# A change to a kernel

A Trainium2 kernel in raw Bass for eight cores. Each change is traced through the code before it is run; then its result is given, and at the end why.

## The inputs

The reference program's inputs, by name, type and shape, before any split over the cores:

~~~text
x: float32 [16, 256, 128]
ctx_512: float32 [16, 1601, 64]
g_xattn: float32 [1]
g_ffn: float32 [1]
L0_xattn_Wk: float32 [128, 128]
L0_xattn_bk: float32 [128]
L0_xattn_Wq: float32 [128, 128]
L0_xattn_bq: float32 [128]
L0_xattn_Wv: float32 [128, 128]
L0_xattn_bv: float32 [128]
L0_xattn_Wck: float32 [64, 128]
L0_xattn_bck: float32 [128]
L0_xattn_Wcq: float32 [128, 128]
L0_xattn_bcq: float32 [128]
L0_xattn_Wcv: float32 [64, 128]
L0_xattn_bcv: float32 [128]
L0_xattn_Wp: float32 [128, 128]
L0_xattn_bp: float32 [128]
L0_ffn_rw1: float32 [128, 512]
L0_ffn_rb1: float32 [512]
L0_ffn_rw2: float32 [512, 8]
L0_ffn_rb2: float32 [8]
L0_ffn_w1: float32 [8, 128, 512]
L0_ffn_b1: float32 [8, 512]
L0_ffn_w2: float32 [8, 512, 128]
L0_ffn_b2: float32 [8, 128]
~~~

## The kernel

This version passes the check below. Parts that the changes do not touch are left out, as marked.

~~~python
from contextlib import ExitStack
import concourse.bass as bass
from concourse import mybir
from concourse.alu_op_type import AluOpType as ALU
F32 = mybir.dt.float32
F32R = mybir.dt.float32r
BF16 = mybir.dt.bfloat16
U32 = mybir.dt.uint32
ACT = mybir.ActivationFunctionType
AX_X = mybir.AxisListType.X
CORES = 8
P = 128
T = 256
C = 128
H = 16
D = C // H
GROUP = 4
GROUPS = H // GROUP
HEAD_ROWS = 4 * D
SHIFT, SHIFT_STEP = 3, 16
HALF = P // 2
HEAD_AT = (0, 2, 1, 3)
VW = D + 1
PAIR = 2
EPS = 1e-5
NEG = -1.0e37
DMA = 16
LEAD = 3
EARLY = 9
WARM_UP = 24
CROSS, SELF = 0, 1
def join_stats(nc, dve, stats, joined, mean, var_eps, joined_1, joined_2, eps_done, count):
    nc.vector.tensor_tensor(joined[:, :, 0:2], stats[:, :, 1:3], stats[:, :, 4:6], ALU.add)
    nc.vector.tensor_tensor(joined[:, :, 2], stats[:, :, 1], stats[:, :, 4], ALU.subtract).then_inc(joined_1, 1)
    dve.wait_ge(joined_1, count)
    nc.vector.tensor_scalar(mean, joined[:, :, 0], 0.5, None, ALU.mult)
    nc.vector.tensor_scalar(joined[:, :, 3], joined[:, :, 1], 1.0 / C, EPS, ALU.mult, ALU.add)
    nc.vector.scalar_tensor_tensor(joined[:, :, 4], joined[:, :, 2], 0.25, joined[:, :, 2], ALU.mult,
                                   ALU.mult).then_inc(joined_2, 1)
    dve.wait_ge(joined_2, count)
    nc.vector.tensor_tensor(var_eps, joined[:, :, 3], joined[:, :, 4], ALU.add).then_inc(eps_done, 1)
def layer(nc, x, ctx_t, w, k_rows, gate_rows, out):
    B = x.shape[0]
    CK, TC = ctx_t.shape[1:]
    NCH = -(-TC // P)
    TAIL = TC - (NCH - 1) * P
    KEYS = T + TC
    KW = T + NCH * P
    STEPS = (NCH - 1) // PAIR + 2
    assert (NCH - 1) % PAIR == 0
    NG = B * GROUPS
    ALL = NG * STEPS
    QUARTERS = 4
    QW = TC // QUARTERS
    LAST_W = TC - (QUARTERS - 1) * QW
    LAST_W += LAST_W % 2
    assert QW % 2 == 0 and LAST_W <= 512
    SCALE = float(D) ** -0.5
    BANKS = 3
    SUB = B * T // P
    E, HID = w["ffn_w"].shape[0], w["rw1"].shape[1]
    M, NE = HID // P, E + 1
    HALVED = 2
    WIDE_FROM = GROUP * (ALL - 10)
    SMALL_BANK = BANKS + 1
    def score_bank(number):
        if number >= WIDE_FROM:
            return (number - WIDE_FROM) % (BANKS + 1)
        s, k = divmod(number, GROUP)
        if k < BANKS:
            return k
        done, d = divmod(s - 1, STEPS)
        small = d in (1, STEPS - LEAD) or (done, d) in ((GROUPS, 2), (GROUPS, 3), (GROUPS + 1, 3), (GROUPS + 1, 4))
        return 0 if small else SMALL_BANK
    def bank_before(number):
        before = number - 1
        while score_bank(before) != score_bank(number):
            before -= 1
        return before
    def hidden_no(e, m, b):
        return b * HALVED * M + e * M + m if e < HALVED else B * HALVED * M + (e - HALVED) * M + m
    def parts_no(e, m, b):
        return b * M + m if e == 1 else B * M + (e - HALVED) * M + m
    UNITS = [("cross", qt, i, kc) for pair in (HEAD_AT[0:2], HEAD_AT[2:4]) for qt in range(2) for kc in range(QUARTERS) for i in pair]
    UNITS += [("self", qt, i, 0) for qt in range(2) for i in (0, 2)]
    NU = len(UNITS)
    FIRST_UNIT_OF = {UNITS.index(("cross", 0, i, 0)): k for k, i in enumerate(HEAD_AT)}
    def half_of(i):
        return slice(i // 2 * HALF, (i // 2 + 1) * HALF)
    UNITS_AHEAD = [5, 3, 4, 5, 4, 5, 5, 5]
    assert len(UNITS_AHEAD) == STEPS and sum(UNITS_AHEAD) == NU
    QSLOTS = 3
    def ahead(s):
        n, pos = divmod(s + LEAD, STEPS)
        if n == 0:
            first, last = (EARLY + (NU - EARLY) * t // (STEPS - LEAD) for t in (s, s + 1))
        else:
            first, last = sum(UNITS_AHEAD[:pos]), sum(UNITS_AHEAD[:pos + 1])
        return n + 1, list(range(first, last))
    with ExitStack() as ctx:
        def sb(name, shape, dt=F32):
            return ctx.enter_context(nc.sbuf_tensor(name, shape, dt))
        def psum(name, shape):
            return ctx.enter_context(nc.psum_tensor(name, shape, F32))
        def sem(name):
            return ctx.enter_context(nc.semaphore(name))
        wc = sb("wc", [P, 2 * C])
        wa = sb("wa", [P, w["wa"].shape[1]])
        wb = sb("wb", [P, w["wb"].shape[1]])
        wq, wk, wcq, bias = wa[:, 0:C], wa[:, C:2 * C], wa[:, 2 * C:3 * C], wa[:, 3 * C:3 * C + 3]
        wv, wp, bv_row, bp_row, gate_in = wb[:, 0:C], wb[:, C:2 * C], wb[:, 2 * C:3 * C], wb[:, 3 * C:4 * C], wb[:, 4 * C:4 * C + 1]
        gate, bp_gated = sb("gate", [P, 1]), sb("bp_gated", [P, C])
        ident_b = sb("ident_b", [P, P], BF16)
# ... lines 114 to 128 left out
        LAST_ROWS = slice(CK - 1, P)
        assert (CK - 1) % 32 == 0
        k_parts = sb("k_parts", [P, 2, KEYS])
        q_parts = sb("q_parts", [P, B, 2, 2, T], F32R)
        kx = sb("kx", [P, GROUPS, KW], F32R)
        KEY_PARTS, QUERY_PARTS = (0, 0, 1), (0, 1, 0)
        q = [sb(f"q{n}", [P, GROUP, 2, T], F32R) for n in range(QSLOTS)]
        v = [sb(f"v{b}", [P, NCH + 2, H, VW]) for b in range(B)]
        max_x, max_s = sb("max_x", [P, GROUP, 2, QUARTERS]), sb("max_s", [P, GROUP, 2])
        neg_max = sb("neg_max", [P, GROUP, 2, 2])
        shift = sb("shift", [P, GROUP * 36], F32R)
        shift_t = sb("shift_t", [P, P], F32R)
        q_rows, head_mask = sb("q_rows", [P, 2, T], F32R), sb("head_mask", [P, GROUP])
        probs = sb("probs", [P, 2, GROUP, PAIR * T])
        y_raw = xn[:, :, :].rearrange("p (s t) c -> p s (t c)", s=2)
        y_rec, y_scaled_sb = sb("y_rec", [P, 4 * GROUP]), sb("y_scaled_sb", [P, 4 * GROUP, D])
        y_tok, y_t = sb("y_tok", [P, B, 2, C]), sb("y_t", [P, T])
        w_raw = ctx_in[:, 0:w["ffn_w"].shape[2]]
        ps_s = psum("ps_s", [P, BANKS, 512])
        ps_a = psum("ps_a", [P, BANKS, 512])
        ps_y = psum("ps_y", [P, 2, T])
        ps_m = psum("ps_m", [P, 512])
        k_flat = k_parts[:, :, :].rearrange("p a n -> p (a n)")
# ... lines 152 to 158 left out
        TR, HW = B * T, M * B * T
        def carve(flat, *widths):
            edges = [sum(widths[:k]) for k in range(len(widths) + 1)]
            assert edges[-1] <= flat.shape[1]
            return [flat[:, a:b] for a, b in zip(edges, edges[1:])]
        def by_m(flat):
            return flat.rearrange("p (m t) -> p m t", t=TR)
# ... lines 166 to 183 left out
        RING_H, RING_O = BANKS, BANKS
# ... lines 185 to 210 left out
        scores_ready, exp_done, pv_done = sem("scores_ready"), sem("exp_done"), sem("pv_done")
# ... lines 212 to 237 left out
        NCK = -(-TC // 512)
        NCV = -(-NCH // 4)
        LATER_COLS = [slice(0, T)] + [slice(T + n * 512, T + min((n + 1) * 512, TC)) for n in range(NCK)]
        LATER_AT = [2, 8, 11, 14, 16]
        assert len(LATER_AT) == len(LATER_COLS)
        CV_BANK = NCV + len(LATER_COLS)
        FIRST_ADDED_AT = [(4, 1), (4, 3), (5, 1)]
        CV_AT = list(range(18, 30))
        ROUTER_STEPS = [ALL - 5, ALL - 4]
        block = ctx.enter_context(nc.Block())
        @block.sync
        def _(sp):
            def load_later_keys(g):
                rows = slice(g * GROUP * D, (g + 1) * GROUP * D)
                for a, part in enumerate(KEY_PARTS):
                    sp.dma_start(kx[a:P:4, g, 0:KEYS].bitcast(F32), k_rows[rows, part, :]).then_inc(kx_in[g], DMA)
            def load_keys(g, cols, done):
                rows = slice(g * GROUP * D, (g + 1) * GROUP * D)
                for a, part in enumerate(KEY_PARTS):
                    if done is kx_in[0] and a == 2 and cols.start == T:
                        sp.wait_ge(ck_lo, NCK)
                    if a == 0:
                        sp.wait_ge(ones_set, g + 1)
                    sp.dma_start(kx[a:P:4, g, cols].bitcast(F32), k_parts[rows, part, cols]).then_inc(done, DMA)
            def load_query_rows(n, kinds, done):
                b, g = divmod(n, GROUPS)
                rows = slice(g * GROUP * D, (g + 1) * GROUP * D)
                for a, part in enumerate(QUERY_PARTS):
                    sp.dma_start(q_rows[a:P:4, kinds, :].bitcast(F32), q_parts[rows, b, part, kinds, :].bitcast(F32)).then_inc(done, DMA)
            def load_queries(n):
                sp.wait_ge(spread_done, n)
                if n == 1:
                    sp.wait_ge(first_spread, GROUP)
                if n == GROUPS:
                    sp.wait_ge(later_lo, 1)
                load_query_rows(n, slice(0, 2), rows_in)
            def store_shift(n):
                sp.wait_ge(shift_t_done, n + 1)
                dst = q[n % QSLOTS][SHIFT:P:SHIFT_STEP, :, :, :].bitcast(F32).rearrange("p i s n -> p (i s n)")
                sp.dma_start(dst, shift_t[:, :].bitcast(F32)).then_inc(shift_in, DMA)
            def load_weights(e):
                if e == 0:
                    sp.wait_ge(ck_ps, B * NCK)
                    sp.wait_ge(cv_ps, B * NCV)
                else:
                    sp.wait_ge(w_split, e)
                src = w["rw1"] if e == 0 else w["ffn_w"][e - 1]
                sp.dma_start(w_raw[:, 0:src.shape[1]], src).then_inc(w_loaded, DMA)
# ... lines 286 to 303 left out
            load_keys(0, slice(0, T), first_own_in)
            load_keys(1, slice(0, KEYS), kx_in[1])
            load_queries(1)
            for n, cols in enumerate(LATER_COLS):
# ... lines 308 to 310 left out
            for g in range(2, GROUPS):
                load_keys(g, slice(0, KEYS), kx_in[g])
            load_queries(2)
            load_weights(0)
            for n in range(1, NG):
                store_shift(n)
                if n == 2:
                    sp.wait_ge(later_k_stored, len(LATER_COLS) * DMA)
                if 2 <= n <= GROUPS + 1:
                    sp.wait_ge(scores_ready, GROUP * STEPS * (n - 1))
                    load_later_keys(n - 2)
                if n + 2 < NG:
                    load_queries(n + 2)
                load_weights(n)
            for e in range(NG, NE):
                load_weights(e)
            sp.wait_ge(gates_t_done, 1)
# ... lines 328 to 338 left out
        def _(pe):
            read_by = {}
            def after_read(bank, reader, count):
                if bank in read_by:
                    pe.wait_ge(*read_by[bank])
                read_by[bank] = (reader, count)
            def score_bank_free(s, k):
                number = GROUP * s + k
                if number < BANKS:
                    pe.wait_ge(*read_by["s", number])
                elif score_bank(number) == SMALL_BANK:
                    after_read("m", exp_done, number + 1)
                elif number == WIDE_FROM + BANKS:
                    pe.wait_ge(unit_reduced, NU * NG)
                else:
                    pe.wait_ge(exp_done, bank_before(number) + 1)
            def scores(s, first):
                n, d = divmod(s, STEPS)
                g, pair = n % GROUPS, HEAD_AT[first:first + 2]
                for k in (first, first + 1):
                    score_bank_free(s, k)
                if d == 0 and first == 0:
                    if n < GROUPS:
                        pe.wait_ge(pads_set, 1)
                    pe.wait_ge(shift_in, (n + 1) * DMA)
                out = [score_banks[score_bank(GROUP * s + k)] for k in (first, first + 1)]
                q_k = [q[n % QSLOTS][half_of(i), i, :, :] for i in pair]
                k_k = [kx[half_of(i), g, :] for i in pair]
                if d < STEPS - 2:
                    for c in range(PAIR):
                        k0 = T + (PAIR * d + c) * P
                        for j in range(2):
                            mm = pe.matmul(out[j][:, c * T:(c + 1) * T], k_k[j][:, k0:k0 + P], q_k[j][:, CROSS, :], start=True, stop=True)
                            if c == PAIR - 1:
                                mm.then_inc(scores_ready, 1)
                else:
                    own, at = (0, T) if d == STEPS - 2 else (1, 0)
                    if own == 0:
                        for j in range(2):
                            pe.matmul(out[j][:, 0:T], k_k[j][:, KW - P:KW], q_k[j][:, CROSS, :], start=True, stop=True)
                    for j in range(2):
                        pe.matmul(out[j][:, at:at + T - own * P], k_k[j][:, own * P:(own + 1) * P], q_k[j][:, SELF, own * P:T],
                                  start=True, stop=True).then_inc(scores_ready, 1)
            def unit(n, u):
                b, g = divmod(n, GROUPS)
                number = NU * n + u
                if n == 0:
                    if u == 0:
                        pe.wait_ge(kx_in[0], 3 * DMA)
                    if u in FIRST_UNIT_OF:
                        pe.wait_ge(first_spread, FIRST_UNIT_OF[u] + 1)
                    if u == NU - GROUP:
                        pe.wait_ge(first_own_in, 3 * DMA)
                        pe.wait_ge(spread_done, 1)
                        pe.wait_ge(mask_set, 1)
                elif u == 0:
                    pe.wait_ge(kx_in[g], (b + 1) * 3 * DMA)
                    pe.wait_ge(spread_done, n + 1)
                if number < BANKS:
                    pe.wait_ge(*read_by["a", number])
                else:
                    pe.wait_ge(unit_reduced, number - BANKS + 1)
                kind, qt, i, kc = UNITS[u]
                out, q_n = ps_a[:, number % BANKS, :], q[n % QSLOTS]
                if kind == "cross":
                    width, k0 = (QW, T + kc * QW) if kc < QUARTERS - 1 else (LAST_W, KEYS - LAST_W)
                    mm = pe.matmul(out[:, 0:width], q_n[half_of(i), i, CROSS, qt * P:(qt + 1) * P], kx[half_of(i), g, k0:k0 + width],
                                   start=True, stop=True)
                else:
                    own = slice(qt * P, (qt + 1) * P)
                    both = out.rearrange("p (h n) -> p h n", n=T)
                    pe.matmul(both[:, :, own], ident_b[:, :], mask_q[:, :].unsqueeze(1).broadcast_to([P, 2, P]),
                              start=True, stop=False, skip_group_check=True)
                    for h in range(2):
                        mm = pe.matmul(both[:, h, 0:(qt + 1) * P], q_n[half_of(i), i + h, SELF, own], kx[half_of(i), g, 0:(qt + 1) * P],
                                       start=False, stop=(h == 1), skip_group_check=True)
                mm.then_inc(unit_ready, 1)
            def pv(s):
                n, d = divmod(s, STEPS)
                b, g = divmod(n, GROUPS)
                if d == 0:
                    if n > 0:
                        pe.wait_ge(y_copied, n)
                    else:
                        pe.wait_ge(y_zeroed, 1)
                        pe.wait_ge(v_ones_set, 1)
                    if g == 0:
                        pe.wait_ge(cv_done, (b + 1) * NCV)
                        pe.wait_ge(v_done, 1)
                if d < STEPS - 2:
                    pe.wait_ge(exp_done, GROUP * (s + 1))
                else:
                    pe.wait_ge(probs_masked, 2 * n + d - (STEPS - 2) + 1)
                for c in range(PAIR if d < STEPS - 1 else 1):
                    t = PAIR * d + c
                    for i in range(GROUP):
                        p_i, v_i, y_i = probs[:, s % 2, i, :], v[b][:, t, GROUP * g + i, :], ps_y[32 * i:32 * i + VW, :, :]
                        if t < NCH:
                            keys = P if t < NCH - 1 else TAIL
                            mm = pe.matmul(y_i[:, CROSS, :], v_i[0:keys, :], p_i[0:keys, c * T:(c + 1) * T],
                                           start=(t == 0), stop=(t == NCH - 1))
                        elif t == NCH:
                            mm = pe.matmul(y_i[:, SELF, :], v_i, p_i[:, T:2 * T], start=True, stop=False)
                        else:
                            mm = pe.matmul(y_i[:, SELF, P:T], v_i, p_i[:, 0:P], start=False, stop=True)
                mm.then_inc(pv_done, 1)
            def shift_job(n):
                pe.wait_ge(shift_lo, n + 1)
                after_read("m", shift_t_done, n + 1)
                pe.transpose(ps_m[:, 0:P], shift[:, 0:P].bitcast(F32),
                             ident[:, :]).then_inc(shift_ps, 1)
            def turn_y(n):
                pe.wait_ge(y_copied, n + 1)
                after_read("m", y_scaled, n + 1)
                for st in range(2):
                    for t in range(2):
                        at = (2 * st + t) * P
                        mm = pe.transpose(ps_m[:, at:at + P], y_raw[:, st, t * P:(t + 1) * P], ident[:, :])
                mm.then_inc(y_turned, 1)
            def turn_heads(b):
                pe.wait_ge(y_added, GROUPS * (b + 1))
                after_read("m", x1_done, b + 1)
                for t in range(2):
                    mm = pe.transpose(ps_m[:, t * P:(t + 1) * P], y_tok[:, b, t, :], ident[:, :])
                mm.then_inc(yt_ps, 1)
            def project(b):
                pe.wait_ge(yt_done, b + 1)
                for t in range(2):
                    mm = pe.matmul(ps_m[:, T + t * C:T + (t + 1) * C], y_t[:, t * P:(t + 1) * P], wp, start=True, stop=True)
                mm.then_inc(out_ps, 1)
            def ck_job(b, n, name, bank):
                after_read(name, *((ck_lo, n + 1) if b == 0 else (later_hi, n + 2)))
                k0, k1 = n * 512, min((n + 1) * 512, TC)
                pe.matmul(bank[:, 0:k1 - k0], wc[:, 0:C], ctx_in[:, k0:k1], start=True, stop=True).then_inc(ck_ps, 1)
            def cv_chunk(b, ch, name, bank):
                n, at = divmod(ch, 4)
                if at == 0:
                    after_read(name, cv_done, b * NCV + n + 1)
                keys = P if ch < NCH - 1 else TAIL
                mm = pe.matmul(bank[0:keys, at * C:(at + 1) * C], ctx_in[:, ch * P:ch * P + keys],
                               wc[:, C:2 * C], start=True, stop=True)
                if at == 3 or ch == NCH - 1:
                    mm.then_inc(cv_ps, 1)
            def qk_job(b, name, bank):
                after_read(name, *((qk_lo, 1) if b == 0 else (later_hi, 1)))
                tokens = xn_t[:, b * T:(b + 1) * T]
                pe.matmul(bank[:, 0:T], wq, tokens, start=True, stop=True)
                pe.matmul(bank[:, T:2 * T], wk, tokens, start=True, stop=True).then_inc(qk_ps, 1)
            def turn_rows(b):
                pe.wait_ge(rows_n_done, b + 1)
                after_read("m", x_lo_done, b + 1)
                for t in range(2):
                    mm = pe.transpose(ps_m[:, t * P:(t + 1) * P], rows_n[:, 2 * b + t, :], ident[:, :])
                mm.then_inc(turned, 1)
            def up(e, m, b=0):
                n = hidden_no(e, m, b)
                if n < RING_H - 1:
                    pe.wait_ge(unit_reduced, NU * NG)
                elif n == RING_H - 1:
                    pe.wait_ge(exp_done, GROUP * ALL)
                else:
                    pe.wait_ge(silu_done, n - RING_H + 1)
                if e < HALVED and m == 0:
                    pe.wait_ge(x_hi_done, b + 1)
                if b == 0 and m == 0:
                    pe.wait_ge(w_split, e + 1)
                cols = slice(m * P, (m + 1) * P)
                rows = slice(b * T, (b + 1) * T) if e < HALVED else slice(0, TR)
                bank = ps_h[:, (n + 1) % RING_H, 0:rows.stop - rows.start]
                pe.matmul(bank, up_hi[:, e, cols], x_hi[:, rows], start=True, stop=False)
                pe.matmul(bank, up_lo[:, e, cols], x_hi[:, rows], start=False, stop=False)
                if e < HALVED and m == 0:
                    pe.wait_ge(x_lo_done, b + 1)
                pe.matmul(bank, up_hi[:, e, cols], x_lo[:, rows], start=False, stop=True).then_inc(up_ready, 1)
            def router_down(b, t):
                if b == 0 and t == 0:
                    pe.wait_ge(fb_in, DMA)
                    pe.wait_ge(y_copied, NG)
                if t == 0:
                    pe.wait_ge(silu_done, hidden_no(0, M - 1, b) + 1)
                t += 2 * b
                for m in range(M):
                    mm = pe.matmul(ps_t[:, t * E:(t + 1) * E], hid[0][:, m, t * P:(t + 1) * P],
                                   rw2_sb[:, m, :], start=(m == 0), stop=(m == M - 1))
                if t % 2 == 1:
                    mm.then_inc(logits_ps, 1)
            def down(e, m, b=0):
                pe.wait_ge(hid_hi_done, parts_no(e, m, b) + 1)
                if m == 0:
                    if e > RING_O:
                        pe.wait_ge(weighed_done, e - RING_O)
                    elif e == 1:
                        pe.wait_ge(exp_done, GROUP * ALL)
                rows = slice(b * T, (b + 1) * T) if e < HALVED else slice(0, TR)
                bank, hs = ps_o[:, (e - 1) % RING_O, rows], e % 2
# ... lines 534 to 539 left out
            def transpose_gates():
                pe.wait_ge(gates_done, 1)
                for t in range(SUB):
                    mm = pe.transpose(ps_t[0:E, t * P:(t + 1) * P], gates[:, t, :], ident[:, :])
                mm.then_inc(gates_ps, 1)
            def turn_sum():
                pe.wait_ge(added, E - 2)
                for t in range(SUB):
                    rows = slice(t * P, (t + 1) * P)
                    mm = pe.transpose(ps_t[:, rows], acc[:, rows], ident[:, :])
                mm.then_inc(sum_ps, 1)
            def turn_last():
                after_read("m", y_done, 1)
                for b in range(B):
                    pe.wait_ge(last_weighed, b + 1)
                    for t in range(2 * b, 2 * b + 2):
                        rows = slice(t * P, (t + 1) * P)
                        mm = pe.transpose(last_banks[b][:, (t - 2 * b) * P:(t - 2 * b + 1) * P], weighed[:, E % 2, rows], ident[:, :])
                    mm.then_inc(ffn_out_ps, 1)
            s_bank = [(("s", n), ps_s[:, n, :]) for n in range(BANKS)]
            a_bank = [(("a", n), ps_a[:, n, :]) for n in range(BANKS)]
            pe.wait_ge(idents_zero, 3)
            for _ in range(WARM_UP):
                pe.matmul(ps_m[:, :], mask_q[:, :], mask_q[:, :].unsqueeze(1).broadcast_to([P, 4, P]), start=True, stop=True)
            pe.wait_ge(idents_set, 2)
            pe.wait_ge(xn_done, 1)
# ... lines 566 to 571 left out
            after_read(a_bank[1][0], cq_lo, 1)
            pe.matmul(a_bank[1][1], wcq, xn_t[:, :], start=True, stop=True).then_inc(cq_ps, 1)
            pe.wait_ge(wc_in, DMA)
            pe.wait_ge(ctx_loaded[0], DMA)
            for n in range(NCK):
                ck_job(0, n, *(s_bank + a_bank)[n])
            qk_job(0, *a_bank[2])
            for ch in range(NCH):
                cv_chunk(0, ch, *s_bank[ch // 4 % BANKS])
            pe.wait_ge(wb_in, DMA)
            after_read("m", v_done, 1)
            for t in range(SUB):
                mm = pe.matmul(ps_m[:, t * C:(t + 1) * C], xn_t[:, t * P:(t + 1) * P], wv, start=True, stop=True)
            mm.then_inc(v_ps, 1)
            for u in range(NU):
                unit(0, u)
                if u == LATER_AT[0]:
                    qk_job(1, *s_bank[NCV % BANKS])
                elif u in LATER_AT:
                    if u == LATER_AT[1]:
                        pe.wait_ge(ctx_loaded[1], DMA)
                    n = LATER_AT.index(u)
                    ck_job(1, n - 1, *s_bank[(NCV + n) % BANKS])
                if u in CV_AT:
                    ch = CV_AT.index(u)
                    cv_chunk(1, ch, *s_bank[(CV_BANK + ch // 4) % BANKS])
            shift_job(0)
            for u in range(EARLY - GROUP):
                unit(1, u)
                for ch in range(len(CV_AT), NCH) if u == 2 else ():
                    cv_chunk(1, ch, *s_bank[(CV_BANK + ch // 4) % BANKS])
            for k in range(GROUP):
                unit(1, EARLY - GROUP + k)
                if k % 2 == 1:
                    scores(0, k - 1)
            for s in range(ALL):
                n, units = ahead(s)
                done, d = divmod(s, STEPS)
                for k in range(GROUP):
                    if n < NG:
                        for u in units[k:k + 1]:
                            unit(n, u)
                    if k == GROUP - 1 and d == 1 and done > 0:
                        turn_y(done - 1)
                    if s + 1 < ALL and k % 2 == 1:
                        scores(s + 1, k - 1)
                if n < NG:
                    for u in units[GROUP:]:
                        unit(n, u)
                if d == STEPS - LEAD and done + 1 < NG:
                    shift_job(done + 1)
                if done == GROUPS and d == 2:
                    turn_heads(0)
                if done == GROUPS and d == 3:
                    project(0)
                if done == GROUPS + 1 and d == 3:
                    turn_rows(0)
                if s in ROUTER_STEPS:
                    up(0, ROUTER_STEPS.index(s))
                pv(s)
            up(0, RING_H - 1)
            turn_y(NG - 1)
            up(0, RING_H)
            up(1, 0)
            turn_heads(B - 1)
            up(1, 1)
            project(B - 1)
            up(1, 2)
            up(1, 3)
            router_down(0, 0)
            router_down(0, 1)
            down(1, 0)
            down(1, 1)
            turn_rows(1)
            down(1, 2)
            down(1, 3)
            for e in range(HALVED):
                for m in range(M):
                    up(e, m, 1)
            for t in range(2):
                router_down(1, t)
            for e in range(HALVED, NE):
                for m in range(M):
                    if e < E:
                        up(e, m)
                    elif m < M - 1:
                        for n in (0, 1) if m == 0 else (m + 1,):
                            up(e, n)
# ... lines 660 to 667 left out
        def _(act):
            def exp(s, k):
                number, i, d = GROUP * s + k, HEAD_AT[k], s % STEPS
                if k == 0 and s >= 2:
                    act.wait_ge(pv_done, s - 1)
                act.wait_ge(scores_ready, number + 1)
                n = PAIR * T if d < STEPS - 1 else P
                act.activation(probs[:, s % 2, i, 0:n], score_banks[score_bank(number)][:, 0:n], ACT.Exp, scale=SCALE).then_inc(exp_done, 1)
            def copy_y(n):
                act.wait_ge(pv_done, STEPS * (n + 1))
                if n >= 1:
                    act.wait_ge(y_turned, n)
                act.activation(y_raw[:, :, :], ps_y[:, :, :], ACT.Copy).then_inc(y_copied, 1)
            def copy_heads(b):
                act.wait_ge(yt_ps, b + 1)
                if b > 0:
                    act.wait_ge(out_ps, b)
                act.activation(y_t[:, :], ps_m[:, 0:T], ACT.Copy).then_inc(yt_done, 1)
            def shift_rows(n):
                act.wait_ge(shift_ps, n + 1)
                if n > 0:
                    act.wait_ge(shift_in, n * DMA)
                act.activation(shift_t[:, :], ps_m[:, 0:P], ACT.Copy).then_inc(shift_t_done, 1)
            def ck(n, bank):
                act.wait_ge(ck_ps, n + 1)
                k0, k1 = n * 512, min((n + 1) * 512, TC)
                act.activation(k_parts[:, 0, T + k0:T + k1].bitcast(F32R), bank[:, 0:k1 - k0], ACT.Copy).then_inc(ck_hi, 1)
            def cv(b, n, bank):
                act.wait_ge(cv_ps, b * NCV + n + 1)
                full = min(4 * n + 4, NCH - 1) - 4 * n
                a = None
                if full > 0:
                    a = act.activation(v[b][:, 4 * n:4 * n + full, :, 0:D],
                                       bank[:, 0:full * C].rearrange("p (a h d) -> p a h d", h=H, d=D), ACT.Copy)
                if 4 * n + 4 >= NCH:
                    a = act.activation(v[b][0:TAIL, NCH - 1, :, 0:D],
                                       bank[0:TAIL, full * C:(full + 1) * C].rearrange("p (h d) -> p h d", d=D), ACT.Copy)
                a.then_inc(cv_done, 1)
            def later_qk(bank):
                act.wait_ge(qk_ps, 2)
                act.activation(later_q, bank[:, 0:T], ACT.Identity, bias=bias[:, 0:1])
                act.activation(q_parts[:, 1, 0, SELF, :], bank[:, 0:T], ACT.Identity, bias=bias[:, 0:1])
                act.activation(later_k[:, 1, 0:T], bank[:, T:2 * T], ACT.Identity, bias=bias[:, 1:2])
                act.activation(later_k[:, 0, 0:T].bitcast(F32R), bank[:, T:2 * T], ACT.Identity, bias=bias[:, 1:2]
                               ).then_inc(later_hi, 1)
            def later_ck(n, bank):
                act.wait_ge(ck_ps, NCK + n)
                cols = LATER_COLS[n]
                act.activation(later_k[:, 1, cols], bank[:, 0:cols.stop - cols.start], ACT.Copy)
                act.activation(later_k[:, 0, cols].bitcast(F32R), bank[:, 0:cols.stop - cols.start], ACT.Copy).then_inc(later_hi, 1)
            def qk(bank):
                act.wait_ge(qk_ps, 1)
                act.activation(q_parts[:, 0, 0, SELF, :], bank[:, 0:T], ACT.Identity, bias=bias[:, 0:1])
                act.activation(k_parts[:, 0, 0:T].bitcast(F32R), bank[:, T:2 * T], ACT.Identity, bias=bias[:, 1:2]).then_inc(qk_hi, 1)
            def rows_hi(b):
                act.wait_ge(turned, b + 1)
                act.activation(x_hi[:, b * T:(b + 1) * T], ps_m[:, 0:T], ACT.Copy).then_inc(x_hi_done, 1)
            def rows_of(e, b):
                return slice(b * T, (b + 1) * T) if e < HALVED else slice(0, TR)
            def silu(e, m, b=0):
                n, rows = hidden_no(e, m, b), rows_of(e, b)
                act.wait_ge(up_ready, n + 1)
                if m == 0 and e == 2:
                    act.wait_ge(logits_ps, B)
                elif m == 0 and e > 2:
                    act.wait_ge(down_ready, e - 2)
                act.activation(hid[e % 2][:, m, rows], ps_h[:, (n + 1) % RING_H, 0:rows.stop - rows.start],
                               ACT.Silu, bias=up_b[:, e, m:m + 1]).then_inc(silu_done, 1)
            def hidden_hi(e, m, b=0):
                rows = rows_of(e, b)
                act.wait_ge(silu_done, hidden_no(e, m, b) + 1)
                act.activation(hid_hi[e % 2][:, m, rows], hid[e % 2][:, m, rows], ACT.Copy).then_inc(hid_hi_done, 1)
            def copy_gates_t():
                act.wait_ge(gates_ps, 1)
                act.activation(gates_t, ps_t[0:E, :], ACT.Copy).then_inc(gates_t_done, 1)
# ... lines 743 to 808 left out
        def _(dve):
            def reduce_unit(n, u):
                number = NU * n + u
                dve.wait_ge(unit_ready, number + 1)
                kind, qt, i, kc = UNITS[u]
                src = ps_a[:, number % BANKS, :]
                if kind == "cross":
                    out, src = max_x[:, i, qt, kc:kc + 1], src[:, 0:QW if kc < QUARTERS - 1 else LAST_W]
                else:
                    out, src = max_s[:, i:i + 2, qt], src.rearrange("p (h n) -> p h n", n=T)[:, :, 0:(qt + 1) * P]
                nc.vector.tensor_reduce(out, src, AX_X, ALU.max).then_inc(unit_reduced, 1)
            def shift_parts(n):
# ... lines 821 to 823 left out
                nc.vector.tensor_reduce(neg_max[:, :, CROSS, :], max_x[:, :, :, :], AX_X, ALU.max, negate=True)
                nc.vector.tensor_scalar(neg_max[:, :, SELF, :], max_s[:, :, :], -1.0, None, ALU.mult).then_inc(neg_done, 1)
                dve.wait_ge(neg_done, n + 1)
                flat = neg_max[:, :, :, :].rearrange("p i s t -> p i (s t)")
# ... lines 828 to 834 left out
            def scale_y(n):
                b, g = divmod(n, GROUPS)
                dve.wait_ge(y_turned, n + 1)
                turned = ps_m[:, :].rearrange("p (a r) -> p a r", r=32)
                nc.vector.reciprocal(y_rec[:, :], turned[:, :, D]).then_inc(y_rec_done, 1)
                dve.wait_ge(y_rec_done, n + 1)
                nc.vector.tensor_tensor(y_scaled_sb[:, :, :], turned[:, :, 0:D],
                                        y_rec[:, :].unsqueeze(2).broadcast_to([P, 4 * GROUP, D]), ALU.mult).then_inc(y_scaled, 1)
                dve.wait_ge(y_scaled, n + 1)
                halves = y_scaled_sb[:, :, :].rearrange("p (s t i) d -> p s t (i d)", s=2, t=2)
                nc.vector.tensor_tensor(y_tok[:, b, :, g * GROUP * D:(g + 1) * GROUP * D], halves[:, CROSS, :, :],
                                        halves[:, SELF, :, :], ALU.add).then_inc(y_added, 1)
            def residual(b):
                dve.wait_ge(out_ps, b + 1)
                dve.wait_ge(x_plus_set, 1)
                nc.vector.scalar_tensor_tensor(x_new[:, 2 * b:2 * b + 2, :], ps_m[:, T:2 * T].rearrange("p (t c) -> p t c", c=C),
                                               gate[:, 0:1], x_in[:, 2 * b:2 * b + 2, :], ALU.mult, ALU.add
                                               ).then_inc(x1_done, 1)
            def norm_rows(b):
                tiles = slice(2 * b, 2 * b + 2)
                dve.wait_ge(x1_done, b + 1)
                for t in range(2 * b, 2 * b + 2):
                    a = nc.vector.bn_stats(stats[:, t, :], x_new[:, t, :])
                a.then_inc(rows_stats_done, 1)
                dve.wait_ge(rows_stats_done, b + 1)
                join_stats(nc, dve, stats[:, tiles, :], joined[:, tiles, :], mean[:, tiles], var_eps[:, tiles],
                           rows_joined_1, rows_joined_2, rows_eps_done, b + 1)
            def scale_rows(b):
                dve.wait_ge(rows_rstd_done, b + 1)
                for g in range(GROUPS):
                    dve.wait_ge(kx_in[g], 3 * DMA)
                for t in range(2 * b, 2 * b + 2):
                    a = nc.vector.tensor_scalar(rows_n[:, t, :], x_new[:, t, :], mean[:, t:t + 1], rstd[:, t:t + 1],
                                                ALU.subtract, ALU.mult)
                a.then_inc(rows_n_done, 1)
            def rows_lo(b):
                dve.wait_ge(x_hi_done, b + 1)
                cols = slice(b * T, (b + 1) * T)
                nc.vector.tensor_tensor(x_lo[:, cols], ps_m[:, 0:T], x_hi[:, cols].bitcast(F32), ALU.subtract
                                        ).then_inc(x_lo_done, 1)
            def hidden_lo(e, m, b=0):
                rows = slice(b * T, (b + 1) * T) if e < HALVED else slice(0, TR)
                dve.wait_ge(hid_hi_done, parts_no(e, m, b) + 1)
                hs = e % 2
                nc.vector.tensor_tensor(hid_lo[hs][:, m, rows], hid[hs][:, m, rows], hid_hi[hs][:, m, rows].bitcast(F32),
                                        ALU.subtract).then_inc(hid_lo_done, 1)
            def weigh_expert(e):
                dve.wait_ge(down_ready, e)
                dve.wait_ge(spread_in[(e - 1) // 2], DMA)
                if e > 3:
                    dve.wait_ge(added, e - 3)
                nc.vector.scalar_tensor_tensor(acc if e == 1 else weighed[:, e % 2, :], ps_o[:, (e - 1) % RING_O, :],
                                               b2_cols[:, e - 1:e], spread[(e - 1) // 2][:, (e - 1) % 2, :], ALU.add, ALU.mult
                                               ).then_inc(weighed_done, 1)
            def weigh_last(b):
                rows = slice(b * T, (b + 1) * T)
                dve.wait_ge(down_ready, E)
                dve.wait_ge(spread_in[(E - 1) // 2], DMA)
                dve.wait_ge(added, E - 3)
                nc.vector.scalar_tensor_tensor(weighed[:, E % 2, rows], ps_o[:, (E - 1) % RING_O, rows], b2_cols[:, E - 1:E],
                                               spread[(E - 1) // 2][:, (E - 1) % 2, rows], ALU.add, ALU.mult).then_inc(last_weighed, 1)
# ... lines 896 to 910 left out
            def probabilities():
                dve.wait_ge(at_done, 1)
                nc.vector.tensor_copy(best_no[:, :, :], best_at[:, :, 0:2]).then_inc(pick_done, 1)
                dve.wait_ge(tanh_done, 1)
                nc.vector.tensor_scalar(prob[:, 0, :], half_tanh, 0.5, 0.5, ALU.mult, ALU.add)
                nc.vector.tensor_scalar(prob[:, 1, :], half_tanh, -0.5, 0.5, ALU.mult, ALU.add).then_inc(prob_done, 1)
            def pick_expert(k):
                dve.wait_ge(pick_done, 1)
                dve.wait_ge(prob_done, 1)
                for t in range(SUB):
                    a = nc.vector.tensor_scalar(pick[:, k, t, :], expert_no[:, :], best_no[:, t, k:k + 1],
                                                prob[:, k, t:t + 1], ALU.is_equal, ALU.mult)
                a.then_inc(picked, 1)
            def add_gates():
                dve.wait_ge(picked, 2)
                nc.vector.tensor_tensor(gates[:, :, :], pick[:, 0, :, :], pick[:, 1, :, :], ALU.add).then_inc(gates_done, 1)
            def add_sum():
                dve.wait_ge(sum_ps, 1)
                nc.vector.scalar_tensor_tensor(y, ps_t.rearrange("p (t c) -> p t c", c=C),
                                               ffn_gate[:, 0:1], x_new[:, :, :], ALU.mult, ALU.add).then_inc(sum_added, 1)
            def finish(b):
                tiles = slice(2 * b, 2 * b + 2)
                dve.wait_ge(ffn_out_ps, b + 1)
                dve.wait_ge(sum_added, 1)
                nc.vector.scalar_tensor_tensor(y[:, tiles, :], last_banks[b][:, 0:T].rearrange("p (t c) -> p t c", c=C),
                                               ffn_gate[:, 0:1], y[:, tiles, :], ALU.mult, ALU.add).then_inc(y_done, 1)
            def lo_part(out_lo, hi, src, bias_col):
                return nc.vector.scalar_tensor_tensor(out_lo, src, bias_col, hi, ALU.add, ALU.subtract)
            def ck(n, bank):
                dve.wait_ge(ck_hi, n + 1)
                k0, k1 = n * 512, min((n + 1) * 512, TC)
                nc.vector.tensor_tensor(k_parts[:, 1, T + k0:T + k1].bitcast(F32R), bank[:, 0:k1 - k0],
                                        k_parts[:, 0, T + k0:T + k1], ALU.subtract).then_inc(ck_lo, 1)
            def qk(bank):
                dve.wait_ge(qk_hi, 1)
                lo_part(q_parts[:, 0, 1, SELF, :], q_parts[:, 0, 0, SELF, :].bitcast(F32), bank[:, 0:T], bias[:, 0:1])
                lo_part(k_parts[:, 1, 0:T].bitcast(F32R), k_parts[:, 0, 0:T], bank[:, T:2 * T], bias[:, 1:2]).then_inc(qk_lo, 1)
            s_bank, a_bank = [ps_s[:, n, :] for n in range(BANKS)], [ps_a[:, n, :] for n in range(BANKS)]
            nc.vector.memset(wc[LAST_ROWS, :], 0.0).then_inc(rows_zeroed, 1)
            nc.vector.memset(ctx_in[LAST_ROWS, :], 0.0).then_inc(rows_zeroed, 1)
            nc.vector.memset(ps_y[:, :, :], 0.0).then_inc(y_zeroed, 1)
            nc.vector.memset(q_rows[:, :, :].bitcast(F32), 0.0).then_inc(q_rows_zeroed, 1)
            nc.vector.memset(shift[:, :].bitcast(F32), 0.0).then_inc(shift_zeroed, 1)
# ... lines 954 to 1044 left out
        def _(pool):
# ... lines 1046 to 1058 left out
            nc.gpsimd.affine_select(out=head_mask[:, :], in_=head_mask[:, :], compare_op=ALU.is_ge, fill=0.0, base=HEAD_ROWS - 1,
                                    pattern=[[HEAD_ROWS, GROUP]], channel_multiplier=-1).then_inc(head_mask_set, 1)
            nc.gpsimd.memset(kx[:, 0, 0:KEYS].bitcast(F32), 1.0).then_inc(ones_set, 1)
            pool.wait_ge(half_set, 1)
            pool.wait_ge(eps_done, 1)
            nc.gpsimd.tensor_tensor(rstd[:, :], var_eps[:, :], minus_half[:, :], ALU.pow).then_inc(rstd_done, 1)
            pool.wait_ge(ck_ps, 1)
            nc.gpsimd.affine_select(out=mask_q[:, :], in_=mask_q[:, :], compare_op=ALU.is_ge, fill=NEG, base=0,
                                    pattern=[[-1, P]], channel_multiplier=1).then_inc(mask_set, 1)
            nc.gpsimd.memset(kx[:, :, KEYS:KW].bitcast(F32), 0.0).then_inc(pads_set, 1)
            for g in range(1, GROUPS):
                nc.gpsimd.memset(kx[:, g, 0:KEYS].bitcast(F32), 1.0).then_inc(ones_set, 1)
            pool.wait_ge(ones_set, GROUPS)
            for b in range(B):
# ... lines 1073 to 1081 left out
            def spread_queries(n):
                if n == 0:
                    pool.wait_ge(own_rows_in, 3 * DMA)
                else:
                    pool.wait_ge(rows_in, 3 * n * DMA)
                if n >= QSLOTS:
                    pool.wait_ge(scores_ready, GROUP * STEPS * (n - QSLOTS + 1))
                kinds = slice(SELF if n == 0 else CROSS, SELF + 1)
                for i in range(GROUP):
                    a = nc.gpsimd.tensor_scalar(q[n % QSLOTS][:, i, kinds, :], q_rows[:, kinds, :].bitcast(F32),
                                                head_mask[:, i:i + 1], None, ALU.mult)
                a.then_inc(spread_done, 1)
            def mask_probs(n):
                for own in range(2):
                    s = STEPS * n + STEPS - 2 + own
                    pool.wait_ge(exp_done, GROUP * (s + 1))
                    at = T * (1 - own)
                    tile = probs[:, s % 2, :, at:at + P]
                    nc.gpsimd.affine_select(out=tile, in_=tile, compare_op=ALU.is_ge, fill=0.0, base=0,
                                            pattern=[[0, GROUP], [1, P]], channel_multiplier=-1).then_inc(probs_masked, 1)
# ... lines 1102 to 1115 left out
            def rows_rstd(b):
                pool.wait_ge(rows_eps_done, b + 1)
                tiles = slice(2 * b, 2 * b + 2)
                nc.gpsimd.tensor_tensor(rstd[:, tiles], var_eps[:, tiles], minus_half[:, tiles], ALU.pow).then_inc(rows_rstd_done, 1)
# ... lines 1120 to 1146 left out
def build(nc, a, out):
    B = a["x"].shape[0]
    gate_rows = nc.dram_tensor("gate_rows", [a["ffn_w"].shape[0], B * T], F32, kind="Internal").ap()
    k_rows = nc.dram_tensor("k_rows", [C, 2, T + a["ctx_t"].shape[2]], F32, kind="Internal").ap()
    layer(nc, a["x"], a["ctx_t"], {n: a[n] for n in ("wc", "wa", "wb", "rw1", "ffn_w", "fb")}, k_rows, gate_rows,
          out.rearrange("b t c -> (b t) c"))
def kernel(**inputs):
# ... lines 1154 to 1159 left out
    def rows(v):
        return np.repeat(v.reshape(1, -1), P, 0)
    def by_partition(v):
        return v.reshape(-1, P).T
# ... lines 1164 to 1182 left out
    aps = {n[3:]: nc.dram_tensor(n, v.shape, _mybir.dt.from_np(v.dtype), kind="ExternalInput").ap()
           for n, v in in_maps[0].items()}
    out = nc.dram_tensor("out", aps["x"].shape, _mybir.dt.from_np(x.dtype), kind="ExternalOutput").ap()
# ... lines 1186 to 1189 left out
~~~

## The check

Each version is built for the chip and then run in the instruction-level simulator with its race detector on. The run must end, and the outputs must be finite and agree with the reference within bounds. A version can fail by a data race, a semaphore race, a deadlock, NaN or inf, wrong values, a read of memory that it has not written, or a refusal by the build. The simulator fills memory that was never written with NaN and refuses most reads of bytes that still belong to an earlier tile. The race detector takes semaphore waits and drains, with what follows from them, as order. Queue order serves between TensorE's matmuls and transposes, except in the row-tile case below; on another engine it does not order a compute instruction's write after an earlier compute instruction's read, whatever the distance. It also counts as data races, when nothing orders them, two engines on one PSUM bank and 32-partition quadrant, reads included; two matmuls from different row tiles of one tiling mode into one bank and quadrant; and two Pool instructions in which different Q7 cores both read or both write the same 16 partitions, the cores being counted from each operand's start partition. A wait on an engine's compute instruction covers its earlier compute instructions. Most reads of SBUF or PSUM bytes last written under another tensor's name are refused, padding included.

## Change 1, to the kernel above

~~~diff
--- before.py
+++ after.py
@@ -85,8 +85,10 @@
     UNITS += [("self", qt, i, 0) for qt in range(2) for i in (0, 2)]
     NU = len(UNITS)
     FIRST_UNIT_OF = {UNITS.index(("cross", 0, i, 0)): k for k, i in enumerate(HEAD_AT)}
-    def half_of(i):
-        return slice(i // 2 * HALF, (i // 2 + 1) * HALF)
+    def unit_rows(n, i):
+        return slice(0, P) if n == 0 else slice(i // 2 * HALF, (i // 2 + 1) * HALF)
+    def score_rows(n, i):
+        return slice(0, P) if n == NG - 1 else slice(i // 2 * HALF, (i // 2 + 1) * HALF)
     UNITS_AHEAD = [5, 3, 4, 5, 4, 5, 5, 5]
     assert len(UNITS_AHEAD) == STEPS and sum(UNITS_AHEAD) == NU
     QSLOTS = 3
@@ -362,8 +364,8 @@
                         pe.wait_ge(pads_set, 1)
                     pe.wait_ge(shift_in, (n + 1) * DMA)
                 out = [score_banks[score_bank(GROUP * s + k)] for k in (first, first + 1)]
-                q_k = [q[n % QSLOTS][half_of(i), i, :, :] for i in pair]
-                k_k = [kx[half_of(i), g, :] for i in pair]
+                q_k = [q[n % QSLOTS][score_rows(n, i), i, :, :] for i in pair]
+                k_k = [kx[score_rows(n, i), g, :] for i in pair]
                 if d < STEPS - 2:
                     for c in range(PAIR):
                         k0 = T + (PAIR * d + c) * P
@@ -399,10 +401,10 @@
                 else:
                     pe.wait_ge(unit_reduced, number - BANKS + 1)
                 kind, qt, i, kc = UNITS[u]
-                out, q_n = ps_a[:, number % BANKS, :], q[n % QSLOTS]
+                rows, out, q_n = unit_rows(n, i), ps_a[:, number % BANKS, :], q[n % QSLOTS]
                 if kind == "cross":
                     width, k0 = (QW, T + kc * QW) if kc < QUARTERS - 1 else (LAST_W, KEYS - LAST_W)
-                    mm = pe.matmul(out[:, 0:width], q_n[half_of(i), i, CROSS, qt * P:(qt + 1) * P], kx[half_of(i), g, k0:k0 + width],
+                    mm = pe.matmul(out[:, 0:width], q_n[rows, i, CROSS, qt * P:(qt + 1) * P], kx[rows, g, k0:k0 + width],
                                    start=True, stop=True)
                 else:
                     own = slice(qt * P, (qt + 1) * P)
@@ -410,13 +412,13 @@
                     pe.matmul(both[:, :, own], ident_b[:, :], mask_q[:, :].unsqueeze(1).broadcast_to([P, 2, P]),
                               start=True, stop=False, skip_group_check=True)
                     for h in range(2):
-                        mm = pe.matmul(both[:, h, 0:(qt + 1) * P], q_n[half_of(i), i + h, SELF, own], kx[half_of(i), g, 0:(qt + 1) * P],
+                        mm = pe.matmul(both[:, h, 0:(qt + 1) * P], q_n[rows, i + h, SELF, own], kx[rows, g, 0:(qt + 1) * P],
                                        start=False, stop=(h == 1), skip_group_check=True)
                 mm.then_inc(unit_ready, 1)
-            def pv(s):
+            def pv(s, c):
                 n, d = divmod(s, STEPS)
                 b, g = divmod(n, GROUPS)
-                if d == 0:
+                if d == 0 and c == 0:
                     if n > 0:
                         pe.wait_ge(y_copied, n)
                     else:
@@ -425,23 +427,25 @@
                     if g == 0:
                         pe.wait_ge(cv_done, (b + 1) * NCV)
                         pe.wait_ge(v_done, 1)
-                if d < STEPS - 2:
+                if c == 0 and d < STEPS - 2:
                     pe.wait_ge(exp_done, GROUP * (s + 1))
-                else:
+                elif c == 0:
                     pe.wait_ge(probs_masked, 2 * n + d - (STEPS - 2) + 1)
-                for c in range(PAIR if d < STEPS - 1 else 1):
-                    t = PAIR * d + c
-                    for i in range(GROUP):
-                        p_i, v_i, y_i = probs[:, s % 2, i, :], v[b][:, t, GROUP * g + i, :], ps_y[32 * i:32 * i + VW, :, :]
-                        if t < NCH:
-                            keys = P if t < NCH - 1 else TAIL
-                            mm = pe.matmul(y_i[:, CROSS, :], v_i[0:keys, :], p_i[0:keys, c * T:(c + 1) * T],
-                                           start=(t == 0), stop=(t == NCH - 1))
-                        elif t == NCH:
-                            mm = pe.matmul(y_i[:, SELF, :], v_i, p_i[:, T:2 * T], start=True, stop=False)
-                        else:
-                            mm = pe.matmul(y_i[:, SELF, P:T], v_i, p_i[:, 0:P], start=False, stop=True)
-                mm.then_inc(pv_done, 1)
+                if c == 1 and d == STEPS - 1:
+                    return
+                t = PAIR * d + c
+                for i in range(GROUP):
+                    p_i, v_i, y_i = probs[:, s % 2, i, :], v[b][:, t, GROUP * g + i, :], ps_y[32 * i:32 * i + VW, :, :]
+                    if t < NCH:
+                        keys = P if t < NCH - 1 else TAIL
+                        mm = pe.matmul(y_i[:, CROSS, :], v_i[0:keys, :], p_i[0:keys, c * T:(c + 1) * T],
+                                       start=(t == 0), stop=(t == NCH - 1))
+                    elif t == NCH:
+                        mm = pe.matmul(y_i[:, SELF, :], v_i, p_i[:, T:2 * T], start=True, stop=False)
+                    else:
+                        mm = pe.matmul(y_i[:, SELF, P:T], v_i, p_i[:, 0:P], start=False, stop=True)
+                if c == 1 or d == STEPS - 1:
+                    mm.then_inc(pv_done, 1)
             def shift_job(n):
                 pe.wait_ge(shift_lo, n + 1)
                 after_read("m", shift_t_done, n + 1)
@@ -607,17 +611,22 @@
             for s in range(ALL):
                 n, units = ahead(s)
                 done, d = divmod(s, STEPS)
-                for k in range(GROUP):
-                    if n < NG:
-                        for u in units[k:k + 1]:
-                            unit(n, u)
-                    if k == GROUP - 1 and d == 1 and done > 0:
-                        turn_y(done - 1)
-                    if s + 1 < ALL and k % 2 == 1:
-                        scores(s + 1, k - 1)
-                if n < NG:
-                    for u in units[GROUP:]:
-                        unit(n, u)
+                units = units if n < NG else []
+                for u in units[0:1]:
+                    unit(n, u)
+                if s + 1 < ALL:
+                    scores(s + 1, 0)
+                for u in units[1:2]:
+                    unit(n, u)
+                pv(s, 0)
+                for u in units[2:3]:
+                    unit(n, u)
+                if d == 1 and done > 0:
+                    turn_y(done - 1)
+                if s + 1 < ALL:
+                    scores(s + 1, 2)
+                for u in units[3:4]:
+                    unit(n, u)
                 if d == STEPS - LEAD and done + 1 < NG:
                     shift_job(done + 1)
                 if done == GROUPS and d == 2:
@@ -628,7 +637,9 @@
                     turn_rows(0)
                 if s in ROUTER_STEPS:
                     up(0, ROUTER_STEPS.index(s))
-                pv(s)
+                pv(s, 1)
+                for u in units[4:5]:
+                    unit(n, u)
             up(0, RING_H - 1)
             turn_y(NG - 1)
             up(0, RING_H)
~~~

### Trace

1. The hunks in order.
 - `half_of` becomes `unit_rows(n, i)` (all 128 rows for n = 0) and `score_rows(n, i)` (all rows for n = NG-1).
 - `scores` slices `q` and `kx` with `score_rows`.
 - `unit` slices `q_n` and `kx` with `unit_rows`, for cross and self units; it writes the `ps_a` banks and increments `unit_ready`.
 - `pv(s)` becomes `pv(s, c)`: one key chunk per call, waits at c = 0, `pv_done` on the last chunk.
 - The main loop is rewritten: units at `units[0:1]` to `units[3:4]` between the halves of `scores` and `pv(s, 0)`, with `turn_y` before `scores(s + 1, 2)`.
 - The tail of the loop calls `pv(s, 1)` and then `units[4:5]`.

2. Row slices: do 128 rows add other heads' terms? `spread_queries` multiplies `q_rows` by `head_mask[:, i:i + 1]` and writes every partition of `q[...][:, i, kinds, :]`, so the other heads' rows are zeros. `store_shift` writes rows 3, 19, ... for every head. `shift` is memset to 0.0, and its width `GROUP * 36` suggests that only a head's own columns are filled; the filling lines of `shift_parts` are left out. The lines that signal `first_spread`, which fill the cross half of `q[0]`, are left out too. Operand legality holds: both operands start at partition 0 with 128 rows. Nothing printed shows a fault here.

3. Row tiles: could full-row and half-row matmuls meet in one bank? A unit waits for `unit_reduced` of number - BANKS + 1 and a score waits for the `exp_done` of the bank's earlier user. Each bank is therefore read out before another matmul overwrites it. Within a self unit of n = 0 all matmuls now use the full array.

4. `pv(s, c)`: with STEPS = 8, d = 0 to 6 makes two calls, each doing four matmuls, and `pv_done` follows c = 1. At d = 7, c = 0 increments `pv_done`, and c = 1 returns before any matmul. That is one increment per step, as `copy_y` and `exp` expect. For d = 6, t = 12 (the tail chunk, cross stop) and t = 13 (self start); for d = 7, t = 14. This agrees with NCH = 13, which `CV_AT` and `range(len(CV_AT), NCH)` also suggest.

5. Does `pv(s, 0)` before `scores(s + 1, 2)` close a cycle? It needs all four exps of step s, whose scores were issued one trip earlier. Those exps need `pv_done` of s - 1, met by `pv(s - 2, 1)`. For `turn_y(done - 1)`, `copy_y` needs `pv_done` of 8·done, issued before d = 0 ends. The ACT main sequence is left out, so the place of `copy_y` in it is not checked. For `shift_job`, at d = 5 the fourth score of the next step uses bank 0, so `bank_before` names k = 0 of that same step. The passing order already required `exp(s + 1, 0)` before `shift_job`. ACT must therefore already take `shift_rows` after every exp of step s, and moving `pv(s, 0)` ahead of `shift_job` adds no cycle there.

6. Bank "m" order: `turn_y` still precedes `scores(s + 1, 2)`, and the other jobs still follow it. The `after_read` entries are registered in the same order as before.

7. Units: does the new loop issue all of them? The old loop issued `units[k:k + 1]` for k = 0..3 and then `units[GROUP:]`, which is everything left. The new one issues indices 0 to 4 only, so any list of more than five loses its end. `UNITS_AHEAD` has a maximum of 5, which suits n ≥ 2 groups. The n == 0 branch of `ahead` uses another formula: `EARLY + (NU - EARLY) * t // (STEPS - LEAD)`.

8. Numbers: NU = 2·2·4·2 + 4 = 36, equal to 5+3+4+5+4+5+5+5. EARLY = 9, so the edges are 9 + 27t // 5 for t = 0..5: 9, 14, 19, 25, 30, 36. The list lengths are 5, 5, 6, 5, 6. At s = 2 the list is 19..24, and `units[4:5]` is unit 23; unit(1, 24) is never issued. At s = 4 the list is 30..35, and unit(1, 35) is never issued.

9. Does any other call cover them? Before the loop, `unit(1, u)` runs u = 0..4 and then 5..8. At s = 5 `ahead` returns n = 2 and starts at unit 0. Nothing covers 24 and 35.

10. Consequence at once: `reduce_unit(1, 24)` is number 60 and waits for `unit_ready` ≥ 61. With unit 60 missing, number 61 brings the count to 61, so DVE reduces bank 0, which still holds number 57. The bank is written and finite, and number 63 waits for `unit_reduced` ≥ 61, so the read is ordered. The maximum is only a softmax shift, so a wrong one need not change the result much. Neither a race nor an unwritten read follows.

11. Does the stream stall early? After both drops, reduction r needs `unit_ready` ≥ r + 1, reached when number r + 2 completes. Unit m waits for `unit_reduced` ≥ m - 2, that is reduction m - 3, which needs unit m - 1. That is earlier in the PE queue, so the units themselves move on. At s = 5 `shift_job(1)` needs reduction 71, whose wait of 72 is met by number 73, unit(2, 1), already issued. In later groups the last reduction r = 36(n + 1) - 1 likewise needs the second unit of the next group, issued ahead of `shift_job` at d = 5.

12. The last group has no next group. SUB = B·T/P, and the two batches of the printed calls give B = 2, NG = 8, ALL = 64. PE issues 288 - 2 = 286 units, so `unit_ready` ends at 286. Reductions 286 and 287 wait for 287 and 288 for ever, and `unit_reduced` cannot exceed 286. At s = 53, `scores(54, 2)` includes number WIDE_FROM + 3 = 219 and executes `pe.wait_ge(unit_reduced, NU * NG)`, 288. PE stops there, `shift_job(7)` is never reached, and DVE is stopped at its own wait.

13. Could another outcome come first? The stale maxima of heads 1 (cross, second query tile) and 2 and 3 (self) could raise exponents in group 1, but an overflow would depend on data and is only possible. The two missing increments hold on every schedule, and no printed line adds them back. The forecast is a hang: PE waits for `unit_reduced` 288 while DVE waits for `unit_ready` 287.

Verdict before the run: it deadlocks (chance of passing: 2 in 100).

### Result

The version deadlocked.

~~~text
DeadlockException: Deadlock detected!
simulate(): machine quiescent with 29 timeline(s) still parked — deadlock:
  core 0 I-180: parked on SemWait { wait: SyncWait { sync_type: semaphore, id: 161, ant_name: Some("shift_t_done"), wait_mode: sem_ge_imm, wait_value: Some(8), wait_reg: None }, receive_overhead_ns: 0 }
  core 0 I-2130: parked on SemWait { wait: SyncWait { sync_type: semaphore, id: 156, ant_name: Some("unit_reduced"), wait_mode: sem_ge_imm, wait_value: Some(288), wait_reg: None }, receive_overhead_ns: 29 }
  core 0 I-3352: parked on SemWait { wait: SyncWait { sync_type: semaphore, id: 163, ant_name: Some("scores_ready"), wait_mode: sem_ge_imm, wait_value: Some(219), wait_reg: None }, receive_overhead_ns: 8 }
  core 0 I-4361: parked on SemWait { wait: SyncWait { sync_type: semaphore, id: 155, ant_name: Some("unit_ready"), wait_mode: sem_ge_imm, wait_value: Some(287), wait_reg: None }, receive_overhead_ns: 7 }
[cut]
~~~

## Trying a fix

Steps 7, 8 and 12 found it: `units[4:5]` drops unit(1, 24) and unit(1, 35). DVE waits for `unit_ready` 287, PE for `unit_reduced` 288; ACT (`scores_ready` 219) and SP (`shift_t_done` 8) wait behind PE. The message is cut. The last slice must take the rest.

~~~diff
--- before.py
+++ after.py
@@ -639,5 +639,5 @@
                     up(0, ROUTER_STEPS.index(s))
                 pv(s, 1)
-                for u in units[4:5]:
+                for u in units[4:]:
                     unit(n, u)
             up(0, RING_H - 1)
~~~

The slices now cover every list, so PE issues 288 units in number order and both waits can be met. The two restored units still precede the next units and `shift_job(1)`. The failing run already passed the new order up to step 53, with DVE kept further behind than it will be now. The remaining risk is a fault hidden in the last ten steps, such as `pv(62, 0)` before `scores(63, 2)` or the full-row scores of the last group; nothing printed shows one. Chance of passing: 90 in 100.

The patched version passed the check.

The run confirms that the open slice `units[4:]` cures the fault and that the last steps, which the failing run had not reached, hold too. It gives up nothing of the change: the row slices, the split `pv` and the new loop order stay, and no wait is added. No hunk was tested alone, and the patched version was not run on a chip.

## Why change 1 failed

The rule comes from the code: a count awaited must be reached by the increments issued. Before the change the loop's last unit slice was `for u in units[GROUP:]`, an open slice that took whatever was left of what `ahead` returned, so a list of six was as safe as one of five. A chip would hang as well (not run): the Trainium skill's page on debugging hangs names unsatisfiable semaphore waits as a cause.

The trace in hindsight. The forecast of the trace was right. Steps 7, 8 and 12 decided it, and the printed waits agree with them; the awaited total NU * NG also settles NG = 8.

Step 3 is false in "a score waits for the `exp_done` of the bank's earlier user": numbers below 3 use `read_by`, the small bank uses `after_read("m", ...)`, and 219 waits for `unit_reduced`, as step 12 itself says. Its clause on units fails in the same way for numbers below 3, which use `read_by["a", number]`.

Step 5 is false in "met by `pv(s - 2, 1)`" when s - 2 ends a group: there `pv(s - 2, 0)` increments, as step 4 states. It is also false at s = 53 in "the fourth score of the next step uses bank 0": that score is number 219, past `WIDE_FROM`, so it uses bank 3 and `bank_before` is not called for it. The sentence after it, that the passing order required `exp(s + 1, 0)` before `shift_job`, therefore has no printed wait behind it at s = 53. The exps of step 53 are still required there, because `shift_job(7)` waits through `after_read` for the `exp_done` of number 215.

Steps 2 and 5 rested partly on left-out lines. The patched version, which keeps the row slices and the split `pv`, settles those doubts for the simulator.

To carry over. When a loop over a work list is unrolled into fixed slices, compute the longest list from every branch that builds it, and compare the total issued with the counts that later waits expect.
